# A change to a kernel

A Trainium2 kernel in raw Bass. Each change is traced through the code before it is run; then its result is given, and at the end why.

## The inputs

From the reference program:

~~~python
kernel_name = 'mk_adj_preln_d1_adj_256_b18c82'
_drawn_inputs = setup_inputs
def setup_inputs(seed: int = 0):
    np.random.seed(seed)
    _w = jnp.asarray
    def _rec_inputs():
        import jax
        import jax.numpy as jnp
        _gk = jax.random.key(seed)
        x = -0.000929 + 1 * jax.random.normal(jax.random.fold_in(_gk, 1), (8192, 256), jnp.float32)
        _w = (1.0 + jnp.arange(8192, dtype=jnp.float32)) ** -0.5
        _w = _w / _w.mean()
        _pij = jnp.clip(0.00195312 * _w[:, None] * _w[None, :], 0.0, 1.0)
        _a = jax.random.uniform(jax.random.fold_in(_gk, 2), (8192, 8192)) < _pij
        _a = jnp.logical_or(_a, jnp.eye(8192, dtype=bool))
        _af = _a.astype(jnp.float32)
        _af = _af * jax.random.uniform(jax.random.fold_in(_gk, 3), (8192, 8192), jnp.float32, 0.05, 1)
        adj = _af
        return x, adj
    x, adj = _rec_inputs()
    def _L0_gnn_setup():
        import jax, jax.numpy as jnp
        import numpy as np
        N = 4096
        IN = 256
        H = 8
        D = 32
        ALPHA = 0.2
        key = jax.random.key(seed)
        ks = jax.random.split(key, 9)
        xav = lambda k, sh: jax.random.normal(k, sh, jnp.float32) * np.float32(np.sqrt(2.0 / (sh[0] + sh[-1])))
        return {'x': jax.random.normal(ks[0], (N, IN), jnp.float32), 'adj_matrix': jax.random.uniform(ks[1], (N, N), jnp.float32), 'W': xav(ks[2], (H * D, IN)), 'We': xav(ks[3], (H, 1)), 'be': jnp.zeros((H,), jnp.float32), 'a_src': xav(ks[4], (H, D)), 'a_dst': xav(ks[5], (H, D)), 'Wr': xav(ks[6], (H * D, IN)), 'br': jnp.zeros((H * D,), jnp.float32)}
    _L0_gnn_all = _L0_gnn_setup()
    _L0_gnn_in = {k: v for k, v in _L0_gnn_all.items() if k in ('W', 'We', 'be', 'a_src', 'a_dst', 'Wr', 'br', )}
    del _L0_gnn_all
    return {
        "x": x,
        "adj": adj,
        "L0_gnn_W": _L0_gnn_in["W"],
        "L0_gnn_We": _L0_gnn_in["We"],
        "L0_gnn_be": _L0_gnn_in["be"],
        "L0_gnn_a_src": _L0_gnn_in["a_src"],
        "L0_gnn_a_dst": _L0_gnn_in["a_dst"],
        "L0_gnn_Wr": _L0_gnn_in["Wr"],
        "L0_gnn_br": _L0_gnn_in["br"],
    }
def setup_inputs(seed=0):
    import zlib
    import numpy as np
    out = dict(_drawn_inputs(seed))
    spreads = {'L0_gnn_be': (0.0, 2.0), 'L0_gnn_br': (0.0, 0.1)}
    factors = {'L0_gnn_We': 2.95, 'L0_gnn_a_src': 2.996}
    for name, (base, spread) in spreads.items():
        noise = np.random.default_rng([zlib.crc32(name.encode()), seed]).standard_normal(out[name].shape)
        drawn = base * np.exp(spread * noise) if base else spread * noise
        out[name] = jnp.asarray(drawn.astype(out[name].dtype))
    for name, factor in factors.items():
        out[name] = (out[name] * factor).astype(out[name].dtype)
    return out
~~~

## The kernel

This version passes the check below. Parts that the changes do not touch are left out, as marked.

~~~python
from contextlib import ExitStack
import numpy as np
import concourse.bass as bass
from concourse import mybir
ALU = mybir.AluOpType
ACT = mybir.ActivationFunctionType
F32 = mybir.dt.float32
U32 = mybir.dt.uint32
I32 = mybir.dt.int32
BF16 = mybir.dt.bfloat16
AX_X = mybir.AxisListType.X
P = 128
N = 8192
IN = 256
H = 8
D = 32
HD = H * D
TILES = N // P
UNITS = TILES // 2
ROW = HD + H
ALPHA = 0.2
EPS = 1e-5
NEG = -1e30
PAD = 8
JBITS = 17
LOW = (1 << JBITS) - 1
GSLOTS = 81
LANES = 4
PIECES = 8
PIECE = N // PIECES
FIRST = 1
HEAD = 9
GROUPS = ((4, (50, 32, 28, 24)),
          (8, (36, 26, 24, 22, 20, 18, 17, 15)),
          (16, (29, 20, 18, 16, 15, 14, 13, 11)),
          (24, (25, 17, 15, 14, 13, 12, 11, 9)),
          (32, (22, 15, 14, 13, 12, 11, 10, 8)),
          (40, (23, 15, 13, 12, 10, 9, 8, 7)),
          (48, (23, 13, 12, 11, 10, 9, 8, 7)),
          (56, (20, 13, 11, 10, 9, 8, 7, 6)))
# ... lines 41 to 47 stand in the diff
KMAX = 8 * (max(DIRECT) // 8 + 1)
VMAX = 8 * max(n for n, _ in SEGS.values())
WIDE = max(len(ks) * (HEAD + 2 * ks[0]) for _, ks in GROUPS)
RANKS = max(len(ks) * (ks[0] + 1) for _, ks in GROUPS)
OUTS = 4
LATE = 3
RES_FIRST = 13
GROUP = 8
HALF = N // 2
QUARTER = N // 4
STEPS = 4 * H
DST_BUFS = 3
TAIL = 51
SMALL_FROM = 50
SMALL = (GSLOTS * ROW - N // 2 - DST_BUFS * QUARTER - 4 * 512) // ROW
MASKED = -2.0 ** 100
# ... lines 64 to 69 stand in the diff
        self.segs, self.power = SEGS[max(a for a in SEGS if a <= t)]
        self.rounds = K // 8 + 1
# ... lines 72 to 78 stand in the diff
        n = self.K - self.act_slots
        cuts = [n * i // self.parts for i in range(self.parts + 1)]
        return list(zip(cuts[:-1], cuts[1:]))
    def slots(self, lo, hi):
        at, n = (self.ring + lo) % self.ring_slots, hi - lo
        first = min(n, self.ring_slots - at)
        return [(lo, at, first)] + ([(lo + first, 0, n - first)] if n > first else [])
    def slot(self, k):
        return self.slots(k, k + 1)[0][1]
class Group:
    def __init__(self, g, t0, ks):
        self.g, self.t0, self.ks, self.n, self.K = g, t0, ks, len(ks), ks[0]
        self.W, self.D = HEAD + 2 * ks[0], ks[0] + 1
        self.first = t0 - FIRST
        self.listed = t0 + self.n - FIRST
def plan():
    sources = [Source(FIRST + i, K, None, None) for i, K in enumerate(DIRECT)]
    units = [Unit(i, K, sources[i], None, None) for i, K in enumerate(DIRECT)]
    groups = []
    for g, (t0, ks) in enumerate(GROUPS):
        group = Group(g, t0, ks)
        groups.append(group)
        for i, K in enumerate(ks):
            sources.append(Source(t0 + i, group.K, group, i))
            units.append(Unit(len(units), K, None, group, i))
    found = [FOUND[u] if u < len(FOUND) else min(len(sources), u + LEAD) for u in range(len(units))]
    for group in groups:
        group.ranked_at = min(u for u in range(len(units)) if found[u] >= group.listed)
# ... lines 107 to 111 left out
    for un in units:
        if un.u == SMALL_FROM:
            at = 0
        un.ring = at
        un.free_at = [owner[un.slot(k)] for k in range(un.K)]
        un.parts_before, un.act_before = part_sums, acts
        for n, (lo, hi) in enumerate(un.dve_parts()):
            for k in range(lo, hi):
                owner[un.slot(k)] = ("part_sum", part_sums + n + 1)
        for k in range(un.K - un.act_slots, un.K):
            owner[un.slot(k)] = ("tile_sum", un.u + 1)
        part_sums += un.parts
        acts += un.act_slots
        at = (at + un.K) % un.ring_slots
        un.gather_seq = issued
        issued += un.K
        if un.u >= LATE:
            units[un.u - LATE].store_seq = issued
            issued += 1
        for group in groups:
            if group.dealt_after == un.u:
                group.deal_seq = issued
                issued += group.n
            if group.loaded_after == un.u:
                group.load_seq = issued
                issued += 1
    for un in units[-LATE:]:
        un.store_seq = issued
# ... lines 140 to 147 stand in the diff
def segments(n, power):
    bounds = [0]
    for s in range(1, n + 1):
        bounds.append(max(bounds[-1] + 8, int(round(N * (s / n) ** power))))
    return bounds
def gat_kernel(nc, x, adj, W, We, be, a_src, a_dst, Wr, br, out):
    table = nc.dram_tensor("table", (N + PAD, ROW), F32, kind="Internal").ap()
    resid = nc.dram_tensor("resid", (N, HD), F32, kind="Internal").ap()
    dst_rows = nc.dram_tensor("dst_rows", (H, N), F32, kind="Internal").ap()
    normed = nc.dram_tensor("normed", (UNITS, P, 2 * IN), F32, kind="Internal").ap()
    with ExitStack() as ctx:
        sources, units, groups, found, steps_taken = plan()
        lists = [nc.dram_tensor(f"lists{group.g}", (group.n * P, group.W), F32, kind="Internal").ap() for group in groups]
        def sb(name, shape, dt=F32):
            return ctx.enter_context(nc.sbuf_tensor(name, shape, dt))
        def sem(name):
            return ctx.enter_context(nc.semaphore(name))
        banks = ctx.enter_context(nc.psum_tensor("banks", [P, 8, 512], F32))
        ps_hnT = banks[:, 0:2, :].rearrange("p u (b n) -> p u b n", b=2)
        ps_hd = banks[:, 2:6, 0:ROW + H].rearrange("p (u b) n -> p u b n", u=2)
        ps_res = banks[:, 4:6, 0:HD]
        ps_dst = banks[:, 6, :]
        ps_w, ps_w2 = banks[:, 6, :], banks[:, 7, :]
        ps_sum = banks[:, 0:2, 0:HD]
        ps_pt = [banks[:, q, :] for q in (2, 3, 6, 7)]
# ... lines 173 to 179 stand in the diff
        eps = sb("eps", [P, 1])
        br_all = sb("br_all", [P, HD])
        be_all = sb("be_all", [P, H])
        we_all = sb("we_all", [P, H])
        seg_base = {(n, w): sb(f"seg_base{n}_{int(10 * w)}", [P, n * 8]) for n, w in sorted({(so.segs, so.power) for so in sources})}
        s_all = sb("s_all", [P, TILES, H])
        flags = sb("flags", [P, TILES])
        flagT = sb("flagT", [TILES, 1])
        flag_row = sb("flag_row", [1, TILES], I32)
        group_row = sb("group_row", [1, TILES // GROUP], I32)
        any_row = sb("any_row", [1, 1], I32)
        adj_sb = sb("adj_sb", [P, 2, N])
        arena = sb("arena", [P, max(GSLOTS * ROW + 4 * WIDE + 2 * IN, 3 * N)])
        gath = arena[:, 0:GSLOTS * ROW].rearrange("p (k r) -> p k r", r=ROW)
        stage, dealt = (arena[:, GSLOTS * ROW + i * 2 * WIDE:GSLOTS * ROW + (i + 1) * 2 * WIDE].rearrange(
            "p (b w) -> p b w", b=2) for i in range(2))
        work = sb("work", [P, max(5 * VMAX + 4 * KMAX, 2 * TILES * D)])
        val8, idx8, jpad, key_lo, key_hi = (work[:, i * VMAX:(i + 1) * VMAX] for i in range(5))
        idx8, jpad, key_lo, key_hi = (w.bitcast(U32) for w in (idx8, jpad, key_lo, key_hi))
        slot_lo, slot_hi = (work[:, 5 * VMAX + i * KMAX:5 * VMAX + (i + 1) * KMAX].bitcast(U32) for i in range(2))
        ahi = sb("ahi", [P, KMAX], U32)
        own = [sb(f"own{i}", [P, HEAD + 2 * K]) for i, K in enumerate(DIRECT)]
        ids = sb("ids", [P, TILES], U32)
        left = [5 * VMAX + 2 * KMAX]
        def spare(width):
            left[0] += width
# ... lines 206 to 227 left out
        def sums_of(u):
            return out_sb[u % OUTS if u < TAIL or u % OUTS < 2 else 2 + u % OUTS]
# ... lines 230 to 258 left out
        h_sb = [work[:, 0:TILES * D], work[:, TILES * D:2 * TILES * D]]
        ot_sb = hx_two[0:D, 0:2, 0:P]
        umax = sb("umax", [P, 2])
        ushift = sb("ushift", [P, 2])
        uleak = sb("uleak", [P, 2])
        nmax = sb("nmax", [P, 2])
        uden2 = sb("uden2", [P, 2, 2])
        uden = sb("uden", [P, 2])
        urec = sb("urec", [P, 2])
        dres = prob[:, 0, 0:HD]
        dout = prob[:, 0, HD:2 * HD]
        at[0] = SMALL * ROW
        first_bias = part(N // 2).bitcast(BF16)
        first_dst = [part(QUARTER) for _ in range(DST_BUFS)]
        first_pt = [part(512) for _ in range(4)]
        assert at[0] <= GSLOTS * ROW
        first_a = adj_sb[:, 1, :]
        first_u = [arena[:, 0:N] if h in (ASIDE_HEAD, ASIDE_HEAD + 2) else adj_sb[:, 0, :] for h in range(H)]
        assert SMALL * ROW >= N
        def own_on_vector(h, r):
            return r % 2 == 1 or h >= ASIDE_HEAD
        def turned_before(h):
            if h == ASIDE_HEAD:
                return None
            return h - 2 if h > ASIDE_HEAD else h - 1
        first_res, first_out = prob[:, 0, 20 * H:20 * H + HD], prob[:, 1, 20 * H:20 * H + HD]
        first_max, first_top, first_leak, first_nmax, first_den, first_rec = (
# ... lines 286 to 292 stand in the diff
            "proj_done", "hd_copied", "s_done", "normed_out0", "normed_out1", "normed_out2", "normed_out3", "hx_in0", "hx_in1", "hx_in2", "res_ps", "res_done",
            "hd_out0", "hd_out1", "res_out0", "res_out1", "res_out2", "dst_ps", "dst_turned", "dst_out", "pad_set", "pad_out", "base_set",
            "lower_set", "consts_set",
            "adj_in00", "adj_in01", "adj_in10", "adj_in11", "maxed", "scanned", "jshift", "masked_keys", "keyed", "sorted_",
            "dec", "decoded", "pre_done", "flag_a", "flag_b",
            "headed", "validated", "counted", "compared", "above_summed", "rank_ps", "rank_picked", "rank_added", "ranked",
            "over_a", "over_b", "over_c",
            "landed0", "landed1", "landed2", "landed3", "z1", "z2", "z3", "z_ready", "exped", "summed_p", "recip",
            "weighted", "part_sum", "tile_sum", "evac",
            "fl_t", "fl_max", "fl_row", "fl_ready", "gr_ready", "act_weighted", "flag_init",
            "d_adj", "d_free", "d_mask", "d_ot", "d_oT", "d_dst0", "d_dst1", "d_w", "d_h0", "d_h1", "d_acc", "d_u1", "d_m1", "d_m2", "d_m", "d_leak", "d_own", "d_src", "d_exp",
            "d_tr", "d_ev", "d_used", "d_pv", "d_sum", "d_rec", "d_fin", "d_res", "d_out")}
        def hold(eng, semaphore, value):
            eng.wait_ge(semaphore, value)
            eng.sem_inc(S["held"], 1)
        def flagged_tiles(eng, body):
            eng.wait_ge(S["any_ready"], 1)
            flagged = eng.value_load(any_row[0:1, 0:1], min_val=0, max_val=1)
            with eng.If(flagged > 0):
                with eng.Fori(0, TILES // GROUP) as gr:
                    some = eng.value_load(group_row[0:1, bass.ds(gr, 1)], min_val=0, max_val=1)
                    with eng.If(some > 0):
                        with eng.Fori(0, GROUP) as r:
                            t = gr * GROUP + r
                            flag = eng.value_load(flag_row[0:1, bass.ds(t, 1)], min_val=0, max_val=1)
                            with eng.If(flag > 0):
                                body(eng, t)
# ... lines 320 to 345 left out
        def _(sp):
# ... lines 347 to 361 left out
            def load_piece(c, n):
                    so, b = sources[c], c % 2
                    cols = slice(n * PIECE, (n + 1) * PIECE)
# ... lines 365 to 369 left out
                    sp.dma_start(adj_sb[:, b, cols], load_adj(so.t)[:, cols]).then_inc(lane, 16)
# ... lines 371 to 386 left out
            sp.dma_start(first_a, load_adj(0)).then_inc(S["t_adj"], 16)
            sp.wait_ge(S["tile_sum"], SMALL_FROM)
            sp.dma_start(first_res, resid[0:P, :]).then_inc(S["t_res"], 16)
            for i in range(STEPS):
                h, r = divmod(i, 4)
                if i >= DST_BUFS:
                    sp.wait_ge(S["t_u"], i - DST_BUFS + 1)
                sp.dma_start(first_dst[i % DST_BUFS], dst_rows[h:h + 1, r * QUARTER:(r + 1) * QUARTER].partition_broadcast(P)[:, 0, :]
                             ).then_inc(S[f"t_dst{i % DST_BUFS}"], 16)
# ... lines 396 to 419 left out
        def _(pool):
# ... lines 421 to 491 left out
            def store(un):
                pool.wait_ge(S["evac"], un.u + 1)
# ... lines 494 to 499 left out
                pool.indirect_dma_start(
                    out[:, :], bass.IndirectOffsetOnAxis(ap=record(un)[:, 0:1].bitcast(U32), axis=0),
                    sums_of(un.u), None,
                    bounds_check=N - 1, oob_is_err=False, compute_op=ALU.add).then_inc(lane, 16)
            def deal(group):
                pool.wait_ge(S["ranked"], group.g + 1)
                for i in range(group.n):
                    lane = turn(group.deal_seq + i)
                    pool.indirect_dma_start(
                        lists[group.g][:, :], bass.IndirectOffsetOnAxis(ap=rank[:, group.g % 2, i:i + 1], axis=0),
                        stage[:, group.g % 2, i * group.W:(i + 1) * group.W], None,
                        bounds_check=group.n * P - 1, oob_is_err=False).then_inc(lane, 16)
            def load_dealt(group):
                landed(pool, group.deal_seq + group.n)
                if group.g == 0:
                    pool.wait_ge(S["dst_out"], 64)
                if group.g >= 2:
                    before = groups[group.g - 2]
                    landed(pool, units[before.first + before.n - 1].store_seq + 1)
                    pool.wait_ge(S["pre_done"], before.first + before.n)
                lane = turn(group.load_seq)
                pool.dma_start(dealt[:, group.g % 2, 0:group.n * group.W].rearrange("p (n w) -> p n w", n=group.n),
                               lists[group.g].rearrange("(n p) w -> p n w", p=P)).then_inc(lane, 16)
            for un in units:
                gather(un)
                if un.u >= LATE:
                    store(units[un.u - LATE])
                for group in groups:
                    if group.dealt_after == un.u:
                        deal(group)
                    if group.loaded_after == un.u:
                        load_dealt(group)
# ... lines 532 to 537 stand in the diff
            v = nc.vector
            for c in range(2):
                dve.wait_ge(S["wt_done"], c + 1)
                v.tensor_copy(w_all[:, c, 0:HD], ps_w[:, 0:HD])
                v.tensor_copy(w_all[:, c, 272:528], ps_w[:, HD:2 * HD])
                v.tensor_copy(w_all[:, c, HD:HD + 16], ps_w2[:, 0:16]).then_inc(S["wt_copied"], 1)
            dve.sem_inc(S["x_free"], 4)
            dve.wait_ge(S["small_in"], 48)
            def normalize(u, q):
                i = u // 4 if isinstance(u, int) else u >> 2
                dve.wait_ge(S[f"x_in{q}"], 16 * i + 16)
                for b in range(2):
                    last = v.bn_stats(stat[:, q, b, :], x_sb[:, q, b, :])
                last.then_inc(S["bn_done"], 1)
                hold(dve, S["bn_done"], u + 1)
                for b in range(2):
                    last = v.bn_aggr(mv[:, q, b, :], stat[:, q, b, :])
                last.then_inc(S["mv_done"], 1)
                dve.wait_ge(S["sd_done"], u + 1)
                v.reciprocal(rstd[:, q, :], sdev[:, q, :]).then_inc(S["rstd_done"], 1)
                dve.wait_ge(S["rstd_done"], u + 1)
                if not isinstance(u, int) or u >= 2:
                    dve.wait_ge(S["hnT_ps"], u - 1)
                for b in range(2):
                    last = v.tensor_scalar(hn[:, q % 2, b, :], x_sb[:, q, b, :], mv[:, q, b, 0:1],
                                           rstd[:, q, b:b + 1], ALU.subtract, ALU.mult)
                last.then_inc(S["hn_done"], 1)
            def add_biases(u, q):
                dve.wait_ge(S["hd_copied"], u + 1)
                v.tensor_copy(sd_all[:, bass.ts(u, 2), :], hd_sb[:, q % 2, :, HD:ROW])
                v.tensor_tensor(s_all[:, bass.ts(u, 2), :], hd_sb[:, q % 2, :, ROW:ROW + H],
                                be_all[:, :].unsqueeze(1).to_broadcast([P, 2, H]), ALU.add).then_inc(S["s_done"], 1)
# ... lines 570 to 586 left out
            def keys(c):
# ... lines 588 to 592 left out
                v.scalar_tensor_tensor(out=jpad[:, 0:VN], in0=idx8[:, 0:VN], scalar=float(1 << JBITS),
                                       in1=seg_base[so.segs, so.power][:, :], op0=ALU.mult, op1=ALU.add
# ... lines 595 to 666 left out
            def count(group):
# ... lines 668 to 680 left out
                v.tensor_reduce(degree[:, 0:n], va, AX_X, ALU.add).then_inc(S["counted"], 1)
# ... lines 682 to 685 left out
                v.tensor_reduce(above_sum[:, 0:D], above[:, 0:n * D].rearrange("p (n d) -> p d n", n=n), AX_X, ALU.add
                                ).then_inc(S["above_summed"], 1)
            def place(group):
# ... lines 689 to 695 left out
                v.tensor_reduce(rank_f[:, 0:n], av, AX_X, ALU.add).then_inc(S["rank_added"], 1)
# ... lines 697 to 704 left out
            def softmax_step(un, m):
# ... lines 706 to 709 left out
                if m == 0:
                    landed(dve, un.gather_seq + K)
                    dve.wait_ge(S["pre_done"], u + 1)
                    for k, at, n in un.slots(0, K):
                        last = v.tensor_tensor(zv[:, k:k + n, :], zv[:, k:k + n, :], gath[:, at:at + n, HD:ROW], ALU.add)
# ... lines 715 to 726 left out
                elif m == 5:
                    dve.wait_ge(S["exped"], u + 1)
                    v.tensor_reduce(rsum[:, :], prh, AX_X, ALU.add).then_inc(S["summed_p"], 1)
                elif m == 6:
                    dve.wait_ge(S["summed_p"], u + 1)
                    v.reciprocal(rinv[:, b, :], rsum[:, :]).then_inc(S["recip"], 1)
            def weight(un):
                dve.wait_ge(S["exped"], un.u + 1)
                for lo, hi in un.dve_parts():
                    for k, at, n in un.slots(lo, hi):
                        gv = gath[:, at:at + n, 0:HD].rearrange("p k (h d) -> p k h d", d=D)
                        pb = prob[:, un.u % 2, k * H:(k + n) * H].rearrange("p (k h) -> p k h", h=H)
                        last = v.tensor_tensor(gv, gv, pb.unsqueeze(3).to_broadcast([P, n, H, D]), ALU.mult)
                    last.then_inc(S["weighted"], 1)
            def evacuate(un):
                u = un.u
                dve.wait_ge(S["tile_sum"], u + 1)
                dve.wait_ge(S["recip"], u + 1)
                if u >= OUTS:
                    landed(dve, units[u - OUTS].store_seq + 1)
                v.tensor_tensor(sums_of(u).rearrange("p (h d) -> p h d", d=D),
                                ps_sum[:, u % 2, :].rearrange("p (h d) -> p h d", d=D),
                                rinv[:, u % 2, :].unsqueeze(2).to_broadcast([P, H, D]), ALU.mult).then_inc(S["evac"], 1)
            def first_scores(i):
                h, r = divmod(i, 4)
                b, cols = h % 2, slice(r * QUARTER, (r + 1) * QUARTER)
                u, w = first_u[h][:, cols], first_dst[i % DST_BUFS]
                if i == 0:
                    dve.wait_ge(S["t_adj"], 16)
# ... lines 756 to 763 stand in the diff
                    if before is None:
                        dve.wait_ge(S["tile_sum"], len(units))
                    elif before >= 0:
                        dve.wait_ge(S["t_tr"], before * 16 + 4 * r + 4)
                    v.tensor_scalar(u, first_a[:, cols], we_all[:, h:h + 1], s_all[:, 0, h:h + 1], ALU.mult, ALU.add
                                    ).then_inc(S["t_own_v"], 1)
# ... lines 770 to 776 stand in the diff
                    v.tensor_reduce(first_top[:, b:b + 1], first_max, AX_X, ALU.max).then_inc(S["t_m1"], 1)
                    dve.wait_ge(S["t_m1"], h + 1)
                    v.scalar_tensor_tensor(out=first_leak[:, b:b + 1], in0=first_top[:, b:b + 1], scalar=ALPHA,
                                           in1=first_top[:, b:b + 1], op0=ALU.mult, op1=ALU.max).then_inc(S["t_m2"], 1)
                    dve.wait_ge(S["t_m2"], h + 1)
                    v.tensor_scalar(first_nmax[:, b:b + 1], first_leak[:, b:b + 1], -1.0, None, ALU.mult
                                    ).then_inc(S["t_m"], 1)
                v.scalar_tensor_tensor(out=u, in0=u, scalar=ALPHA, in1=u, op0=ALU.mult, op1=ALU.max
                                       ).then_inc(S["t_leak"], 1)
            def first_finish(h):
                b = h % 2
                dve.wait_ge(S["t_exp"], 4 * h + 4)
                v.tensor_reduce(first_den[:, b:b + 1], first_sum[:, b, :], AX_X, ALU.add).then_inc(S["t_sum"], 1)
                dve.wait_ge(S["t_sum"], h + 1)
                v.reciprocal(first_rec[:, b:b + 1], first_den[:, b:b + 1]).then_inc(S["t_rec"], 1)
                if h == 0:
                    dve.wait_ge(S["t_res"], 16)
                dve.wait_ge(S["t_rec"], h + 1)
                dve.wait_ge(S["t_oT"], h + 1)
                v.scalar_tensor_tensor(out=first_out[:, h * D:(h + 1) * D], in0=ps_out[:, b, :],
                                       scalar=first_rec[:, b:b + 1], in1=first_res[:, h * D:(h + 1) * D],
                                       op0=ALU.mult, op1=ALU.add).then_inc(S["t_fin"], 1)
            def first_step(i):
                if i < STEPS:
                    first_scores(i)
                if i % 4 == 1 and i >= 9:
                    first_finish(i // 4 - 2)
            def flag_columns():
                dve.wait_ge(S["fl_t"], 1)
                v.tensor_reduce(flagT[:, :], ps_flag[0:TILES, 0:P], AX_X, ALU.max).then_inc(S["fl_max"], 1)
            def flag_rows():
                dve.wait_ge(S["fl_row"], 1)
                v.tensor_scalar(flag_row[:, :], ps_flag_row[0:1, 0:TILES], 0.0, None, ALU.is_gt).then_inc(S["fl_ready"], 1)
                dve.wait_ge(S["fl_ready"], 1)
                v.tensor_reduce(group_row[:, :], flag_row[:, :].rearrange("p (g r) -> p g r", r=GROUP), AX_X, ALU.max
                                ).then_inc(S["gr_ready"], 1)
                dve.wait_ge(S["gr_ready"], 1)
                v.tensor_reduce(any_row[:, :], group_row[:, :], AX_X, ALU.max).then_inc(S["any_ready"], 1)
            done_finds = 1
            for un in units[:TAIL]:
# ... lines 817 to 825 left out
                c = done_finds if done_finds < found[un.u] else None
                steps = 0 if c is None else 2 * sources[c].rounds
                if c is not None:
                    find(c)
                for m in range(max(steps, 4)):
                    if m < steps:
                        sort_step(c, m)
                    if m < 4:
                        softmax_step(un, m)
                if c is not None:
                    decode(c)
                    done_finds += 1
                if un.u:
                    evacuate(units[un.u - 1])
                for group in groups:
                    if group.placed_at == un.u:
                        place(group)
                for m in range(4, 7):
                    softmax_step(un, m)
                weight(un)
                for group in groups:
                    if group.ranked_at == un.u and not group.at_once:
                        count(group)
            for un in units[TAIL:]:
                for m in range(4):
                    softmax_step(un, m)
# ... lines 852 to 864 stand in the diff
            evacuate(units[-1])
            for i in range(steps_taken, STEPS + 4):
                first_step(i)
            first_finish(H - 1)
            done = dve.alloc_register("dense_dve")
            dve.reg_mov(done, 0)
            def dense_tile(dve, t):
                    n = dve.snap(done)
                    dve.wait_ge(S["d_adj"], n * 16 + 16)
                    v.tensor_scalar(bias_m, a_t, 0.0, NEG, ALU.is_le, ALU.mult).then_inc(S["d_mask"], 1)
                    hold(dve, S["d_mask"], n + 1)
                    def scores(g, h, b):
                        u = [u_sb[b][:, r * HALF:(r + 1) * HALF] for r in range(2)]
                        def leak(r):
                            v.scalar_tensor_tensor(out=u[r], in0=u[r], scalar=ALPHA, in1=u[r],
                                                   op0=ALU.mult, op1=ALU.max).then_inc(S["d_leak"], 1)
                        hold(dve, S["d_pv"], g + 1)
                        v.tensor_scalar(u[0], a_t[:, 0:HALF], we_all[:, bass.ds(h, 1)],
                                        s_all[:, bass.ds(t, 1), bass.ds(h, 1)].rearrange("p a h -> p (a h)"),
                                        ALU.mult, ALU.add).then_inc(S["d_own"], 1)
                        for r in range(2):
                            dve.wait_ge(S[f"d_dst{r}"], n * (16 * H) + (h * 16 + 16))
                            w = dst_bc[:, r * HALF:(r + 1) * HALF]
                            v.tensor_tensor(w, w, bias_m[:, r * HALF:(r + 1) * HALF], ALU.add).then_inc(S["d_w"], 1)
                        for r in range(2):
                            hold(dve, S["d_src"] if r else S["d_own"], g + 1)
                            hold(dve, S["d_w"], g * 2 + (r + 1))
                            v.tensor_tensor_reduce(u[r], u[r], dst_bc[:, r * HALF:(r + 1) * HALF], 1.0, -3e38,
                                                   ALU.add, ALU.max, umax[:, r:r + 1]).then_inc(S["d_u1"], 1)
                        dve.wait_ge(S["d_u1"], g * 2 + 3)
                        leak(0)
                        dve.wait_ge(S["d_u1"], g * 2 + 4)
# ... lines 897 to 905 left out
                    def finish(g, h, b):
                        dve.wait_ge(S["d_exp"], g * 2 + 2)
                        v.tensor_tensor(uden[:, b:b + 1], uden2[:, b, 0:1], uden2[:, b, 1:2], ALU.add
# ... lines 909 to 913 left out
                        v.scalar_tensor_tensor(out=dout[:, bass.ts(h, D)], in0=ps_out[:, b, :],
                                               scalar=urec[:, b:b + 1], in1=dres[:, bass.ts(h, D)],
                                               op0=ALU.mult, op1=ALU.add).then_inc(S["d_fin"], 1)
# ... lines 917 to 931 left out
        def _(act):
# ... lines 933 to 981 left out
            def exps(un):
                u, K, b = un.u, un.K, un.u % 2
                act.wait_ge(S["z_ready"], u + 1)
                if u >= 2:
                    act.wait_ge(S["act_weighted"], units[u - 1].act_before)
                s.activation(prob[:, b, 0:K * H], pre[:, b, 0:K * H], ACT.Exp).then_inc(S["exped"], 1)
                act.wait_ge(S["exped"], u + 1)
                for k in range(K - un.act_slots, K):
# ... lines 990 to 1020 left out
            def first_exp(h, r):
                act.wait_ge(S["t_leak"], 4 * h + r + 1)
                act.wait_ge(S["t_m"], h + 1)
                u = first_u[h][:, r * QUARTER:(r + 1) * QUARTER]
# ... lines 1025 to 1032 left out
            def first_step(i):
                h, r = divmod(i, 4)
                if h:
                    if r == 0:
                        first_exp(h - 1, 0)
                    if r < 3:
                        first_exp(h - 1, r + 1)
                    if r == 0 and h >= 2:
                        first_sums_out(h - 2)
                    for q in range(4 * r, 4 * r + 4):
                        seen = (h - 1) * 16 + q + 1
                        act.wait_ge(S["t_tr"], seen)
                        if seen > 4:
                            act.wait_ge(S["t_used"], seen - 4)
                        s.activation(first_pt[q % 4], ps_pt[q % 4], ACT.Copy).then_inc(S["t_ev"], 1)
                if h < H and r == (1 if h else 3):
                    if h == 0:
                        landed(act, units[TAIL - 1].store_seq + 1)
                        act.wait_ge(S["over_c"], len(groups))
                        act.wait_ge(S["flag_b"], TILES - FIRST)
                        for b in range(2):
                            act.wait_ge(S[f"hd_out{b}"], 16 * (UNITS // 2))
                    if h >= 2:
                        act.wait_ge(S["t_used"], (h - 1) * 16)
                    act.dma_start(h_sb[h % 2][:, :].rearrange("p (c d) -> p c d", d=D),
                                  table[PAD:PAD + N, h * D:(h + 1) * D].rearrange("(c p) d -> p c d", p=P)
                                  ).then_inc(S[f"t_h{h % 2}"], 16)
                if h < H and not own_on_vector(h, r):
                    if i == 0:
                        act.wait_ge(S["t_adj"], 16)
                        act.wait_ge(S["scanned"], segs_before[-1] + sources[-1].segs)
                    cols = slice(r * QUARTER, (r + 1) * QUARTER)
                    s.activation(first_u[h][:, cols], first_a[:, cols], ACT.Identity, scale=we_all[:, h:h + 1],
                                 bias=s_all[:, 0, h:h + 1]).then_inc(S["t_own"], 1)
            prepare(units[0])
            for un in units:
                late = un.u + 1 < len(units) and (un.steps or units[un.u + 1].place == 0)
                if un.u + 1 < len(units) and not late:
                    prepare(units[un.u + 1])
                for i in un.steps:
                    first_step(i)
                exps(un)
                if late:
                    prepare(units[un.u + 1])
                if un.u and RES_FIRST + un.u - 1 < TILES:
                    residual(RES_FIRST + un.u - 1)
            for i in range(steps_taken, STEPS + 4):
                first_step(i)
# ... lines 1081 to 1133 left out
        def _(pe):
# ... lines 1135 to 1186 left out
            def tile_sums(un):
                u, K = un.u, un.K
                if u >= 2:
                    pe.wait_ge(S["evac"], u - 1)
# ... lines 1191 to 1196 left out
                if not un.act_slots:
# ... lines 1198 to 1200 left out
                for n in range(un.act_slots):
                    k = K - un.act_slots + n
# ... lines 1203 to 1226 left out
            def first_step(i):
                h, r = i // 4 - 1, i % 4
                if h < 0:
                    return
                hv = h_sb[h % 2][:, :].rearrange("p (c d) -> p c d", d=D)
                def turn_back(g):
                    pe.wait_ge(S["t_ot"], g + 1)
                    m.transpose(ps_out[:, g % 2, :], ot_sb[:, g % 2, :], ident[0:D, 0:D]).then_inc(S["t_oT"], 1)
                def weighted(q):
                    if q == 0:
                        pe.wait_ge(S[f"t_h{h % 2}"], 16 * (h // 2 + 1))
                    pe.wait_ge(S["t_ev"], h * 16 + q + 1)
                    for j in range(4):
                        last = m.matmul(ps_acc[:, h % 2, :], hv[:, 4 * q + j, :], first_pt[q % 4][:, j * P:(j + 1) * P],
                                        start=(q == 0 and j == 0), stop=(q == 15 and j == 3))
                    last.then_inc(S["t_used"], 1)
                pe.wait_ge(S["t_exp"], 4 * h + r + 1)
                for q in range(4 * r, 4 * r + 4):
                    for j in range(4):
                        last = m.transpose(ps_pt[q % 4][:, j * P:(j + 1) * P],
                                           first_u[h][:, (4 * q + j) * P:(4 * q + j + 1) * P], ident[:, :])
                    last.then_inc(S["t_tr"], 1)
                    if q == 1 and h:
                        turn_back(h - 1)
                    if q >= 2:
                        weighted(q - 2)
                if r == 3:
                    weighted(14)
                    weighted(15)
                    if h == H - 1:
                        turn_back(h)
            for un in units:
                for group in groups:
                    if group.at_once and group.ranked_at == un.u:
                        ranks(group)
                ahead = units[un.u + 1].steps if un.u >= TAIL and un.u + 1 < len(units) else []
                if un.u == TAIL:
                    for i in un.steps:
                        first_step(i)
                for i in ahead:
                    first_step(i)
                tile_sums(un)
                if RES_FIRST + un.u < TILES:
                    residual(RES_FIRST + un.u)
                for group in groups:
                    if group.ranked_at == un.u and not group.at_once:
                        ranks(group)
                if un.u == TAIL:
                    pe.wait_ge(S["over_c"], len(groups))
                    pe.wait_ge(S["flag_b"], TILES - FIRST)
                    m.transpose(ps_flag[0:TILES, 0:P], flags[:, :], ident[:, :]).then_inc(S["fl_t"], 1)
                if un.u == TAIL + 1:
                    pe.wait_ge(S["fl_max"], 1)
                    m.matmul(ps_flag_row[0:1, 0:TILES], flagT[:, :], ident[0:TILES, 0:TILES], start=True, stop=True
                             ).then_inc(S["fl_row"], 1)
            for i in range(steps_taken, STEPS + 4):
                first_step(i)
            pe.sem_inc(S["d_pv"], 2)
            pe.sem_inc(S["d_used"], 4)
            done = pe.alloc_register("dense_pe")
            pe.reg_mov(done, 0)
            def dense_tile(pe, t):
                    n = pe.snap(done)
                    def turn_back(g, b):
                        hold(pe, S["d_ot"], g + 1)
                        m.transpose(ps_out[:, b, :], ot_sb[:, b, :], ident[0:D, 0:D]).then_inc(S["d_oT"], 1)
                    def head(h, b, landed, first=False):
                        g = n * H + h
                        pe.wait_ge(S[f"d_h{b}"], n * (16 * H // 2) + landed)
                        hv = h_sb[b][:, :].rearrange("p (c d) -> p c d", d=D)
                        def weighted(q):
                            pe.wait_ge(S["d_ev"], g * 16 + (q + 1))
                            for r in range(4):
                                last = m.matmul(ps_acc[:, b, :], hv[:, 4 * q + r, :],
                                                pt_sb[q % 4][:, r * P:(r + 1) * P], start=(q == 0 and r == 0),
                                                stop=(q == 15 and r == 3))
                            return last.then_inc(S["d_used"], 1)
                        for q in range(16):
                            if q % 8 == 0:
                                pe.wait_ge(S["d_exp"], g * 2 + (q // 8 + 1))
                            for r in range(4):
                                last = m.transpose(ps_pt[q % 4][:, r * P:(r + 1) * P],
                                                   u_sb[b][:, (4 * q + r) * P:(4 * q + r + 1) * P], ident[:, :])
                            last.then_inc(S["d_tr"], 1)
                            if q == 1 and not first:
                                turn_back(g - 1, 1 - b)
                            if q >= 2:
# ... lines 1314 to 1347 left out
~~~

## The check

Each version is built for the chip and then run in the instruction-level simulator with its race detector on. The run must end, and the outputs must be finite and agree with the reference within bounds. A version can fail by a data race, a semaphore race, a deadlock, NaN or inf, wrong values, a read of memory that it has not written, or a refusal by the build. The simulator fills memory that was never written with NaN and refuses most reads of bytes that still belong to an earlier tile.

## Change 1, to the kernel above

~~~diff
--- before.py
+++ after.py
@@ -41,7 +41,7 @@
 DIRECT = (75, 61, 58)
 SEGS = {1: (35, 2.3), 2: (26, 2.0), 3: (19, 2.0), 4: (17, 1.9), 8: (14, 2.1), 14: (12, 1.8), 16: (9, 2.0), 24: (9, 2.1), 32: (7, 2.0),
         48: (7, 1.6)}
-FOUND = (5, 7, 10, 12, 15, 16, 18, 20, 21, 22)
+FOUND = (5, 8, 11, 14, 16, 17, 18, 20, 21, 22)
 LEAD = 13
 GMAX = max(len(ks) for _, ks in GROUPS)
 KLIST = max(ks[0] for _, ks in GROUPS)
@@ -64,6 +64,7 @@
 PACE = 9.0
 ASIDE_HEAD = 5
 HOOKED = 6
+MASKED_ASIDE = 22
 class Source:
     def __init__(self, t, K, group, place):
         self.t, self.K, self.group, self.place = t, K, group, place
@@ -72,7 +73,7 @@
 class Unit:
     def __init__(self, u, K, source, group, place):
         self.u, self.K, self.source, self.group, self.place = u, K, source, group, place
-        self.act_slots = 0 if u >= TAIL else K // 2 if K < 18 else 10 if K < 20 or K > 38 else 14 if K < 32 else 16
+        self.act_slots = K // 3 if u >= TAIL else K // 2 if K < 18 else 10 if K < 20 or K > 38 else 14 if K < 32 else 16
         self.ring_slots = SMALL if u >= SMALL_FROM else GSLOTS
         self.parts = 2 if K < 30 else 3 if K < 40 else 8
     def dve_parts(self):
@@ -140,8 +141,8 @@
         issued += 1
     passed, taken = 0.0, 0
     for un in units:
-        passed += 1.35 * (un.K + 1) if un.u >= TAIL else 0.0
-        un.steps = range(taken, min(STEPS, int(passed / PACE)))
+        passed += (1.35 * (un.K + 1) if un.u >= TAIL else 0.0) + (2 * PACE if un.u == TAIL else 0.0)
+        un.steps = range(taken, min(4 * ASIDE_HEAD, int(passed / PACE)))
         taken = max(taken, un.steps.stop)
     assert taken <= 4 * ASIDE_HEAD
     return sources, units, groups, found, taken
@@ -173,7 +174,7 @@
         ps_acc = banks[0:D, 4:6, 0:P]
         ps_out = banks[:, 4:6, 256:256 + D]
         ps_rank, ps_above = banks[:, 2, :], banks[:, 3, :]
-        ps_flag, ps_flag_row = banks[:, 4, 384:512], banks[:, 5, 384:512]
+        ps_flag, ps_flag_row = banks[:, TAIL % 2, 384:512], banks[:, 1 - TAIL % 2, 384:512]
         ident = sb("ident", [P, P])
         ones = sb("ones", [P, P])
         w_all = sb("w_all", [P, 2, 528])
@@ -286,7 +287,7 @@
             own[0][:, lo:hi] for lo, hi in ((0, 4), (4, 6), (6, 8), (8, 10), (10, 12), (12, 14)))
         first_sum = own[0][:, 16:24].rearrange("p (b r) -> p b r", b=2)
         S = {n: sem(n) for n in (
-            "t_adj", "t_res", "t_dst0", "t_dst1", "t_dst2", "t_h0", "t_h1", "t_bias", "t_own", "t_own_v", "t_w", "t_u", "t_leak", "t_m1", "t_m2", "t_m",
+            "t_adj", "t_res", "t_dst0", "t_dst1", "t_dst2", "t_h0", "t_h1", "t_bias", "t_masked", "t_own", "t_own_v", "t_w", "t_u", "t_leak", "t_m1", "t_m2", "t_m",
             "t_exp", "t_tr", "t_ev", "t_used", "t_ot", "t_oT", "t_sum", "t_rec", "t_fin", "t_out", "any_ready",
             "ones_set", "held", "ident_set", "blk_zero", "blk_in", "w_in", "small_in", "wt_done", "wt_copied",
             "x_in0", "x_in1", "x_in2", "x_in3", "x_free", "bn_done", "mv_done", "sd_done", "eps_set", "rstd_done", "hn_done", "hnT_ps", "hnT_done",
@@ -532,6 +533,12 @@
             for un in units[-LATE:]:
                 store(un)
             landed(pool, units[-1].store_seq + 1)
+            pool.wait_ge(S["t_bias"], 1)
+            for i in range(MASKED_ASIDE, STEPS):
+                r, w = i % 4, first_dst[i % DST_BUFS]
+                pool.wait_ge(S[f"t_dst{i % DST_BUFS}"], 16 * (i // DST_BUFS + 1))
+                nc.gpsimd.tensor_tensor(w, w, first_bias[:, r * QUARTER:(r + 1) * QUARTER], ALU.add
+                                        ).then_inc(S["t_masked"], 1)
             pool.sem_inc(S["d_free"], 1)
         @block.vector
         def _(dve):
@@ -756,8 +763,10 @@
                     dve.wait_ge(S["tile_sum"], SMALL_FROM)
                     v.tensor_scalar(first_bias, first_a, 0.0, MASKED, ALU.is_le, ALU.mult).then_inc(S["t_bias"], 1)
                     dve.wait_ge(S["t_bias"], 1)
-                dve.wait_ge(S[f"t_dst{i % DST_BUFS}"], 16 * (i // DST_BUFS + 1))
-                v.tensor_tensor(w, w, first_bias[:, cols], ALU.add).then_inc(S["t_w"], 1)
+                if i < MASKED_ASIDE:
+                    dve.wait_ge(S[f"t_dst{i % DST_BUFS}"], 16 * (i // DST_BUFS + 1))
+                if i < MASKED_ASIDE:
+                    v.tensor_tensor(w, w, first_bias[:, cols], ALU.add).then_inc(S["t_w"], 1)
                 own_done = [j for j in range(i + 1) if own_on_vector(*divmod(j, 4)) == own_on_vector(h, r)]
                 if own_on_vector(h, r):
                     before = turned_before(h)
@@ -770,7 +779,10 @@
                     dve.wait_ge(S["t_own_v"], len(own_done))
                 else:
                     dve.wait_ge(S["t_own"], len(own_done))
-                dve.wait_ge(S["t_w"], i + 1)
+                if i < MASKED_ASIDE:
+                    dve.wait_ge(S["t_w"], i + 1)
+                else:
+                    dve.wait_ge(S["t_masked"], i + 1 - MASKED_ASIDE)
                 v.tensor_tensor_reduce(u, u, w, 1.0, -3e38, ALU.add, ALU.max, first_max[:, r:r + 1]).then_inc(S["t_u"], 1)
                 dve.wait_ge(S["t_u"], i + 1)
                 if r == 3:
@@ -852,13 +864,13 @@
                 for group in groups:
                     if group.placed_at == un.u:
                         place(group)
+                for i in un.steps:
+                    first_step(i)
+                evacuate(units[un.u - 1])
                 if un.u == TAIL + 1:
                     flag_columns()
                 if un.u == TAIL + 2:
                     flag_rows()
-                for i in un.steps:
-                    first_step(i)
-                evacuate(units[un.u - 1])
                 for m in range(4, 7):
                     softmax_step(un, m)
                 weight(un)
~~~

### Trace

1. The hunks, in order.
- `FOUND`: larger early entries; touches `found`, `group.ranked_at` and the plan built from them.
- `MASKED_ASIDE = 22`: new constant.
- `act_slots`: `K // 3` in place of 0 for `u >= TAIL`; touches `gath` slots, `act_weighted`, `dve_parts`.
- `un.steps`: two paces added at `TAIL`, capped at `4 * ASIDE_HEAD` = 20; touches `steps_taken`.
- `ps_flag`, `ps_flag_row`: from banks 4 and 5 to banks `TAIL % 2` = 1 and 0, columns 384:512.
- New semaphore `t_masked`.
- Pool: for i = 22..31 adds `first_bias` into `first_dst[i % 3]` and increments `t_masked`.
- `first_scores`: the vector add and its `t_dst` wait only for i < 22.
- `first_scores`: waits `t_w` for i < 22, `t_masked` afterwards.
- Vector tail loop: `flag_columns` and `flag_rows` move behind `first_step` and `evacuate`.

2. The pool adds. Operands are `first_dst` (fp32) and `first_bias` (bf16 view), both parts of `arena` in SBUF, so GpSimd touches no PSUM. Writer of `first_bias`: the vector `tensor_scalar` that increments `t_bias`, awaited by `pool.wait_ge(S["t_bias"], 1)`. For i = 22: buffer 1, wait `t_dst1 >= 16 * (7 + 1)` = 128; loads into buffer 1 are i = 1, 4, ..., 22, eight loads, 128. For i = 31: buffer 1, 16 * 11 = 176, eleven loads. Can a later load fill the count? The load for i + 3 waits `t_u >= i + 1`, which follows the vector reduce of step i, which waits `t_masked >= i + 1 - 22`. One load per buffer is in flight.

3. Does the pool loop form a cycle? It starts after `landed(pool, units[-1].store_seq + 1)`. Units number 3 + 4 + 7 * 8 = 63, u = 0..62. The cap keeps `steps_taken <= 20`, so steps 22..31 on the vector engine come after `evacuate(units[-1])`, on which the last store depends. `t_w` counts 22 at i = 21, matching `i + 1`; `t_masked` reaches 10 at i = 31, matching `31 + 1 - 22`. Consecutive pool adds use buffers 1, 2, 0, and reuse of a buffer passes through `t_masked`, `t_u`, `t_dst`. The removed wait on `t_dst` is replaced by that chain.

4. The new step plan. Group 48 has first = 47, so units 47..54 have K = 23, 13, 12, 11, 10, 9, 8, 7; unit 51 has K = 10. `passed` at u = 51 is 14.85 + 18 = 32.85, steps 0..2. u = 52: 46.35, steps 3, 4. u = 53: 58.5, step 5. u = 54: 69.3, step 6. u = 55 (K = 20): 97.65, steps 7..9. By u = 62 the sum is 193.5, 21 steps, capped to 20. The assert holds.

5. Tensor-engine order around the flags. At u = 51: `first_step` 0..2, then ahead 3 and 4 (step 4 waits `t_exp >= 1`), `tile_sums(51)`, `residual` skipped because 13 + 51 = 64 is not below 64, then the transpose into `ps_flag`. At u = 52: step 5, `tile_sums(52)`, `fl_max` wait, matmul into `ps_flag_row`. At u = 53: step 6, `tile_sums(53)`, and so on.

6. Is the transpose into bank 1 apart from `evacuate(51)`? `ps_sum = banks[:, 0:2, 0:HD]`, so unit 51 sums into bank 1, columns 0:256, and the vector engine reads it in `evacuate(51)` after `tile_sum >= 52`. The transpose follows `tile_sums(51)` and waits only `over_c` and `flag_b`, not `evac`. It writes partitions 0:64, columns 384:512 of bank 1, while `evacuate(51)` reads all 128 partitions of bank 1. The Trainium skill, "PSUM — Partial Sum Buffer", states that two engines on one bank and quadrant at once collide even at disjoint columns. Vector order in the u = 52 trip: `softmax_step` 0..3, `first_step(3)`, `first_step(4)`, `evacuate(51)`. Is there an indirect chain from the transpose to that read? `first_scores(3)` and `first_scores(4)` wait on `t_own_v`/`t_own`, `t_dst`, `t_w`; for h = 1, `turned_before` gives 0 and r = 0 uses the scalar path, whose wait for `t_tr` comes from tensor step 4, issued before `tile_sums(51)`. No printed wait on `fl_t` precedes `evacuate(51)` any longer, since `flag_columns` moved behind it. The bytes are disjoint; the bank is shared with no order.

7. The reader of `ps_flag`. `flag_columns` waits `fl_t >= 1` and reads bank 1, columns 384:512, after `evacuate(51)`. `evacuate(51)` increments `evac` to 52, which releases `tile_sums(53)` (`evac >= u - 1` = 52) into bank 1. But at u = 52 the tensor engine waits `fl_max >= 1` before the flag-row matmul, and `tile_sums(53)` comes after it in program order. That pair is ordered by `fl_max`.

8. The matmul into `ps_flag_row`, bank 0, partition 0, columns 384:448, with `start=True`. It follows `tile_sums(52)`, whose group in bank 0 has finished, and the skill's PSUM page states that matmuls complete in program order and that the first-matmul flag clears bits, not data, so the sums of unit 52 stay readable. Its wait `fl_max` comes from the u = 52 vector trip; `evacuate(52)` reads bank 0 in the u = 53 trip after `tile_sum >= 53`, which precedes the matmul. The matmul and `evacuate(52)` both follow `flag_columns` and have no wait between them. `first_scores(5)` has r = 1, waits `t_tr >= 8`, given by tensor step 5, issued before `tile_sums(52)`. A second unordered same-bank pair stands in quadrant 0.

9. `flag_rows` reads bank 0 after `evacuate(52)`, which raises `evac` to 53 and releases `tile_sums(54)` into bank 0. Before it the tensor engine runs steps 7..9 ahead, needing `t_exp >= 4` and onward, which needs `first_scores(7)` and later on the vector engine, issued in the u = 55 trip. Correction: tensor step i handles h = i // 4 - 1, so step 9 needs `t_exp >= 6`, from `first_exp(1, 1)` behind `first_scores(5)`, issued before `flag_rows`. The weighting waits in `tile_sums` lines 1191 to 1203 are left out; `weight(54)` comes after `flag_rows` on the vector engine.

10. Deadlock check on step 9's trip: scalar `first_step(8)` is issued in unit 55's trip, after `exps(54)`, while the tensor engine runs step 8 before `tile_sums(54)`. Scalar step 8 runs `first_exp(1, 0)`, needing `t_leak >= 5`, given at u = 52, and `exps(54)` needs `z_ready` of unit 54, before `evacuate(53)`. No printed cycle appears; `prepare` is left out.

11. `act_slots` in the tail: K = 10 gives 3 scalar slots and vector cuts 0, 3, 7; K = 6 gives 2 and cuts 0, 2, 4, none empty. The scalar weighting lines 990 to 1020 are left out. `FOUND` stays increasing and meets `u + LEAD` = 23 at u = 10; the lines that derive `placed_at` and `dealt_after` are left out.

12. Weighing. The pool adds are ordered by `t_dst`, `t_masked` and `t_u`, and the counts agree. Two same-bank pairs lack any printed wait: the flag transpose against `evacuate(51)` in bank 1, met first, and the flag-row matmul against `evacuate(52)` in bank 0. Their bytes are disjoint, so a failure depends on bank-level ordering being enforced. The forecast is a PSUM bank conflict reported as a data race, with a pass as the next most likely result.

Verdict before the run: it fails with a data race (chance of passing: 42 in 100).

### Result

The version failed with a data race.

~~~text
PsumBankConflict: PSUM bank conflict (core 0): DVE READ(banks) and the earlier PE WRITE(banks) both use PSUM bank 1, partitions 0-31, and nothing orders them: the earlier instruction is PE instruction #1666 and engine DVE is only synchronized with PE instructions through #1665.
Prior Instruction I-25187 :  PE Matmult wait:S[flag_b]>=63 out=[dt.float32@banks_set+896:[[4096, 64], [1, 128]]] in=[dt.float32@ident_set:[[128, 128], [1, 128]], dt.float32@flags_set:[[64, 128], [1, 64]]] start_tensor_calc=True stop_tensor_calc=True is_transpose=True tile_size=(128, 64) tile_position=(0, 0)  update:S[fl_t]++1
Current Instruction I-15301 : DVE TensorTensor wait:S[landed3]>=4496 out=[dt.float32@w_all_set+800:[[1056, 128], [1, 256]]] in=[dt.float32@banks_set+512:[[4096, 128], [1, 256]], dt.float32@rinv_set+8:[[16, 128], [1, 8], [0, 32]]] op=AluOpType.mult  update:S[evac]++1
~~~

## Trying a fix

Step 6 found this fault: PE #1666 is the flag transpose (`fl_t`), the DVE TensorTensor is `evacuate(51)`, and DVE is synchronized only through #1665. Step 8 names its twin in bank 0. Moving both flag readers ahead of `evacuate` puts the `fl_t` and `fl_row` waits before those reads.

~~~diff
--- before.py
+++ after.py
@@ -867,9 +867,9 @@
                 for i in un.steps:
                     first_step(i)
-                evacuate(units[un.u - 1])
                 if un.u == TAIL + 1:
                     flag_columns()
                 if un.u == TAIL + 2:
                     flag_rows()
+                evacuate(units[un.u - 1])
                 for m in range(4, 7):
                     softmax_step(un, m)
~~~

`evacuate(51)` now follows the wait on `fl_t`, and `evacuate(52)` the wait on `fl_row`. The flag reads precede the `evac` counts that release `tile_sums(53)` and `tile_sums(54)`. No cycle appears: the transpose and the flag-row matmul need `tile_sums` of 51 and 52, whose `evac` waits are 50 and 51. The remaining risk lies in faults the message hid, in the scalar slots of the tail or the pool adds, whose neighbouring lines are partly left out. A pass is more likely. Chance of passing: 77 in 100.

The patched version passed the check.

The pass confirms that the conflict in bank 1 is gone and that no deadlock or other fault appears; the patched version was not run on a chip. It cures the fault: the waits on `fl_t` and `fl_row` now stand before the two reads. It gives up one part of the change, the flag readers behind `evacuate`, so units 51 and 52 are evacuated only after the flag transpose and matmul. The twin in bank 0 was never reported alone.

## Why change 1 failed

The deciding rule is in the message and in the Trainium skill, "PSUM — Partial Sum Buffer": two engines on one bank and quadrant at once collide even at disjoint columns, with an error status and mostly wrong data for the reader. A chip would be harmed whenever the two overlap (not run). Before the change the flag tiles sat in banks 4 and 5, which `evacuate` does not read, and the flag readers also stood ahead of it.

The trace in hindsight. Step 6 decided it, and the message confirms the bank-level checking that step 12 left in doubt. Step 9 is false in "step 9 needs `t_exp >= 6`, from `first_exp(1, 1)` behind `first_scores(5)`": the count is right, but `first_exp` also waits `t_m >= h + 1` = 2, given in `first_scores(7)`, after `flag_rows`. Step 10 omits the same wait when it names only `t_leak >= 5`. Steps 9, 10 and 11 rested on left-out lines. The second pair of step 8 was not run to a report; in the patched version `flag_rows` waits on `fl_row` before `evacuate(52)`.

To carry over. When a PSUM tile is moved into spare columns of a bank that another engine still reads or writes, list every access to that bank in the same 32-partition quadrants, and find an order, by a wait or a chain of waits, between each new access and each access by another engine; disjoint columns give no protection.
